# A change to a kernel

A Trainium2 kernel in raw Bass. Each change is traced through the code before it is run; then its result is given, and at the end why.

## The kernel

This version passes the check below. Parts that the changes do not touch are left out, as marked.

~~~python
import concourse.bass as bass
from concourse import mybir
from contextlib import ExitStack
N_TABLES = 26
CHUNKS = 8
SELECTED = 12
def dlrm_tower_kernel(nc, ids, ids_rows, dense, sel_tables, tables, second, w1, w2, b2, w3, out):
    f32, f32r, i32 = mybir.dt.float32, mybir.dt.float32r, mybir.dt.int32
    ACT, ALU = mybir.ActivationFunctionType, mybir.AluOpType
    P = 128
    T = ids.shape[1]
    S = len(sel_tables)
    F = S + 1 + len(tables)
    M = len(tables)
    RP = sel_tables[0].shape[0] // CHUNKS
    R = F // 2
    Q = 4
    SLOT = 32
    SB = P // Q
    U = 4
    HB = SB // U
    NS = R + 1
    NK = -(-NS // Q)
    NG = -(-M // Q)
    H1, H2 = w1.shape[2], w2.shape[2]
    C1 = H1 // P
    HH, CH = H1 // 2, C1 // 2
    BP = T * P
    TB = 4
    BY_DMA = 3
    IB = 3
    HT = 4
    RB = 2
    GB = 3
    WS = 2
    WARM = 6
    FILL = 2
    WV = -(-(NK + 1) // WS)
    LEAD = RP - RP % 16
    table_parts = [slice(0, LEAD), slice(LEAD, RP)]
    HALF = CHUNKS * P // 2
    steps = [tuple(range(i, min(i + 2, S))) for i in range(0, S, 2)]
    NSTEP = len(steps)
    def step_of(i):
        return [n for n in range(NSTEP) if i in steps[n]][0]
    def group(q):
        return range(Q * q, min(Q * q + Q, M))
    def moved(t):
        return (t, "moved", None)
    groups = [(t, q) for t in (0, 1) for q in range(NG)]
    AFTER = [max(0, min(n - 1, NG)) for n in range(NSTEP + 1)]
    turns = groups + [moved(0)]
    for t in range(1, T - 1):
        turns += [(t + 1, 0), (t + 1, 1), (t - 1, None), (t + 1, 2), moved(t)] + [(t + 1, q) for q in range(3, NG)]
    turns += [(T - 2, None), moved(T - 1), (T - 1, 0, None), (T - 1, 1, None)]
    def turns_after(n):
        return turns[AFTER[n]:AFTER[n + 1]]
    bank_of = [4 + n % 2 if n < AFTER[-1] else 3 + (n - AFTER[-1] + 1) % 3 for n in range(len(turns))]
    def user_before(n):
        return max([m for m in range(n) if bank_of[m] == bank_of[n]], default=None)
    def by_act(n):
        return n < AFTER[-1] or (turns[n][-1] is not None and turns[n][1] < 2)
    def act_turns(n):
        return len([m for m in range(n) if by_act(m)])
    def dve_turns(n):
        return n - act_turns(n)
    def loads(i):
        return sum(len(table_parts) if n < S else 1 for n in range(i % TB, i + 1, TB))
    def piece(i):
        return slice(WS * (i - S), min(WS * (i - S + 1), NK + 1))
    def by_dve(n, c):
        return (CHUNKS - 1) * n + c + 1
    def used(n, c):
        return CHUNKS * n + c + 1
    with ExitStack() as ctx:
        def sb(name, shape, dt=f32):
            return ctx.enter_context(nc.sbuf_tensor(name, shape, dt))
        def sem(name):
            return ctx.enter_context(nc.semaphore(name))
        ids_sb = sb("ids_sb", [P, T, M], i32)
        ids_short_rows = nc.dram_tensor("ids_short_rows", [S, BP], mybir.dt.int16).ap()
# ... lines 82 to 84 left out
        feats = sb("feats", [P, T, SB, Q, SLOT])
# ... lines 86 to 92 left out
        onehots = sb("onehots", [P, CHUNKS, 2, BP], f32r)
# ... lines 94 to 98 left out
        dense_hi = sb("dense_hi", [P, T, P], f32r)
        dense_lo = sb("dense_lo", [P, T, P], f32r)
        picked = [sb(f"picked{i}", [P, NK, Q, SB]) for i in range(2)]
        sampled = [ids_bc[i][:, 0, :].rearrange("p (k n) -> p k n", k=NK) for i in range(2)]
        pairs_hi = [sb(f"pairs_hi{i}", [P, NK, P], f32r) for i in range(2)]
        ids_f = pairs_hi[0][0:S].rearrange("p k n -> p (k n)")
        pairs_lo = [sb(f"pairs_lo{i}", [P, NK, P], f32r) for i in range(2)]
        spare = onehots[:].rearrange("p c e n -> p (c e n)")[:, 0:2 * (NK + 1) * H1]
        w1_hi, w1_lo = (spare.rearrange("p (v k n) -> p v k n", v=2, n=H1)[:, v] for v in (0, 1))
        w2_hi = sb("w2_hi", [P, C1, H2], f32r)
        w2_lo = sb("w2_lo", [P, C1, H2], f32r)
        w3_bc = sb("w3_bc", [P, H2])
        b2_sb = sb("b2_sb", [2, H2])
        b2_hi = sb("b2_hi", [2, H2], f32r)
        b2_rows = sb("b2_rows", [2, H2], f32r)
# ... lines 114 to 119 left out
        y = sb("y", [P, T])
        y_rows = h2w3[0:T, 0:P]
        second_sb = sb("second_sb", [P, Q, NK], i32)
        second_of = sb("second_of", [P, NK, Q], i32)
        banks = ctx.enter_context(nc.psum_tensor("banks", [P, 8, H1], f32))
        l1_ps, l2_ps = banks[:, 6, :], banks[:, 7, :]
        l2_last = banks[:, 2, :]
        def bank(n, k):
            return banks[:, 2 * (n % 2) + k, :]
        def tr_ps(n):
            return banks[:, bank_of[n], :].rearrange("p (c n) -> p c n", n=P)
        def gram_ps(u):
            return banks[:, u % GB, 0:HB * SLOT].rearrange("p (i g) -> p i g", g=SLOT)
        def l1_half(e):
            return l1_ps[:, 0:HH] if e == 0 else banks[:, 1, 0:HH]
        def tab_part(i, part):
            return (tab_lo if part else tab_hi)[i % HT][0:RP, :, :]
        def onehot(n, c):
            return onehots[0:RP, c, 0:len(steps[n]), :]
        def ids_of(n):
            return (ids_bc[n % 2] if n < BY_DMA else ids_bc_h[n % IB])[:, 0:len(steps[n]), :]
        def landed(n):
            return 16 * sum(len(steps[m]) for m in range(n, BY_DMA - 1, -IB))
# ... lines 143 to 160 left out
        hi_ready = sem("hi_ready")
        lo_ready = sem("lo_ready")
        onehot_by_dve = sem("onehot_by_dve")
        distance_ready = sem("distance_ready")
        onehot_by_act = sem("onehot_by_act")
        onehot_used = sem("onehot_used")
        selected_copied = sem("selected_copied")
        zeroed = sem("zeroed")
        ident_ready = sem("ident_ready")
        pads_ready = sem("pads_ready")
        transposed = sem("transposed")
        turn_by_act = sem("turn_by_act")
        turn_by_dve = sem("turn_by_dve")
# ... lines 174 to 183 left out
        picked_by_dve = sem("picked_by_dve")
# ... lines 185 to 195 left out
        def turn_views(t, q):
            w = len(group(q))
            src = tr_ps(turns.index((t, q)))[:, 0:w, :].rearrange("p f n -> p n f")
            dst = feats[:, t, :, :, S + 1 + Q * q:S + 1 + Q * q + w].rearrange("p i s f -> p (i s) f")
            return src, dst
        def picked_views(t, h, which):
            src = gram_ps(U * t + h)[:, :, R * which:R * which + NS].rearrange("p i g -> p g i")
            dst = picked[t % 2][:, :, :, HB * h:HB * (h + 1)]
            return src, dst.rearrange("p k j i -> p (k j) i")[:, 0:NS, :]
        def moved_view(t):
            return tr_ps(turns.index(moved(t)))
        block = ctx.enter_context(nc.Block())
        @block.sync
        def _(sp):
            sp.dma_start(ids_i, ids_rows).then_inc(ids_rows_loaded, 16)
            for i in range(S + WV + 1):
                if i >= TB:
                    sp.wait_ge(lo_ready, i - TB + 1)
                if i < S:
                    src = sel_tables[i].rearrange("(p c) d -> p (c d)", c=CHUNKS)
                    if i == 0:
                        part = table_parts[0]
                        sp.dma_start(stage[0][part, 0:HALF], src[part, 0:HALF]).then_inc(half_loaded, 16)
                        sp.dma_start(stage[0][part, HALF:], src[part, HALF:]).then_inc(stage_loaded[0], 16)
                    else:
                        for part in table_parts:
                            sp.dma_start(stage[i % TB][part, :], src[part, :]).then_inc(stage_loaded[i % TB], 16)
                else:
                    src = w1[:, piece(i), :] if i < S + WV else w2
                    src = src.rearrange("p c n -> p (c n)")
                    sp.dma_start(stage[i % TB][:, 0:src.shape[1]], src).then_inc(stage_loaded[i % TB], 16)
                if i == 1:
                    sp.wait_ge(ids_short, 1)
# ... lines 229 to 255 left out
        def _(pe):
            def warm_up(count):
                for _ in range(count):
                    nc.tensor.transpose(banks[:, 4, 0:P], ident[:], ident[:])
            def spread_ids(n):
                if n == 0:
                    pe.wait_ge(ids_float, 1)
                    pe.wait_ge(ident_r_ready, 1)
                else:
                    pe.wait_ge(ids_copied, n)
                if n == 1:
                    pe.wait_ge(second_ids_copied, 1)
                for k, i in enumerate(steps[n]):
                    last = nc.tensor.matmul(banks[:, 6 + k, :], ident_r[:, i:i + 1].to_broadcast([S, P]), ids_f,
                                            start=True, stop=True)
                last.then_inc(ids_spread, 1)
            def select_first():
                pe.wait_ge(half_hi_ready, 1)
                for c in range(CHUNKS):
                    if c == CHUNKS // 2:
                        pe.wait_ge(hi_ready, 1)
                        spread_ids(1)
                    if c < CHUNKS - 1:
                        pe.wait_ge(onehot_by_dve, by_dve(0, c))
                    else:
                        pe.wait_ge(onehot_by_act, 1)
                    nc.tensor.matmul(bank(0, 0), tab_part(0, 0)[:, c, :], onehots[0:RP, c, 0, :], start=(c == 0),
                                     stop=False)
                    if c < CHUNKS - 1:
                        warm_up(FILL)
                for k, part in ((1, 0), (0, 1), (1, 1)):
                    if part == 0:
                        pe.wait_ge(hi_ready, k + 1)
                    else:
                        pe.wait_ge(lo_ready, k + 1)
                    for c in range(CHUNKS):
                        last = nc.tensor.matmul(bank(0, k), tab_part(k, part)[:, c, :], onehots[0:RP, c, k, :],
                                                start=(part == 0 and c == 0), stop=(part == 1 and c == CHUNKS - 1))
                        if (k, part) == (1, 1):
                            last.then_inc(onehot_used, 1)
            def select_step(n):
                pe.wait_ge(hi_ready, steps[n][-1] + 1)
                pe.wait_ge(lo_ready, steps[n][-1] + 1)
                if n >= 2:
                    pe.wait_ge(selected_copied, n - 1)
                for c in range(CHUNKS):
                    if c < CHUNKS - 1:
                        pe.wait_ge(onehot_by_dve, by_dve(n, c))
                    else:
                        pe.wait_ge(onehot_by_act, n + 1)
                    for k, i in enumerate(steps[n]):
                        for part in (0, 1):
                            last = nc.tensor.matmul(bank(n, k), tab_part(i, part)[:, c, :], onehots[0:RP, c, k, :],
                                                    start=(c == 0 and part == 0),
                                                    stop=(c == CHUNKS - 1 and part == 1))
                    last.then_inc(onehot_used, 1)
            def free_turn(n):
                before = user_before(n)
                if before is None:
                    if bank_of[n] == 3:
                        pe.wait_ge(selected_copied, NSTEP)
                elif by_act(before):
                    pe.wait_ge(turn_by_act, act_turns(before + 1))
                else:
                    pe.wait_ge(turn_by_dve, dve_turns(before + 1))
            def transpose_group(t, q):
                n = turns.index((t, q))
                pe.wait_ge(gathered[t][q], 16 * len(group(q)))
                free_turn(n)
                for c, m in enumerate(group(q)):
                    last = nc.tensor.transpose(tr_ps(n)[:, c, :], rows[:, t % RB, m, :], ident[:])
                last.then_inc(transposed, 1)
            def gram(t, h):
                u = U * t + h
                if u == 0:
                    pe.wait_ge(selected_copied, NSTEP)
                    pe.wait_ge(dense_copied, 1)
                if h == 0:
                    turned = [turns.index((t, q)) for q in range(NG)]
                    pe.wait_ge(turn_by_act, max(act_turns(n + 1) for n in turned if by_act(n)))
                    if t >= 1:
                        pe.wait_ge(turn_by_dve, max(dve_turns(n + 1) for n in turned if not by_act(n)))
                if u >= GB:
                    pe.wait_ge(picked_by_dve, u - GB + 1)
                for i in range(HB):
                    for s in range(Q):
                        x = feats[:, t, HB * h + i, s, 0:F]
                        last = nc.tensor.matmul(gram_ps(u)[SLOT * s:SLOT * s + F, i, 0:F], x, x, start=True, stop=True)
                last.then_inc(gram_done, 1)
            def move_picked(t):
                n = turns.index(moved(t))
                pe.wait_ge(sampled_ready, t + 1)
                free_turn(n)
                for k in range(NK):
                    last = nc.tensor.transpose(tr_ps(n)[:, k, :], sampled[t % 2][:, k, :], ident[:])
                last.then_inc(transposed, 1)
            def dense_products(t, acc, cols):
                nc.tensor.matmul(acc, dense_hi[:, t, :], w1_hi[:, 0, cols], start=True, stop=False)
                nc.tensor.matmul(acc, dense_hi[:, t, :], w1_lo[:, 0, cols], start=False, stop=False)
                nc.tensor.matmul(acc, dense_lo[:, t, :], w1_hi[:, 0, cols], start=False, stop=False)
            def layer1_dense(t):
                if t == 0:
                    pe.wait_ge(ids_copied, BY_DMA)
                    pe.wait_ge(dense_lo_ready, 1)
                    pe.wait_ge(lo_ready, S + 1)
                else:
                    pe.wait_ge(h1_ready, t)
                dense_products(t, l1_ps, slice(0, H1))
            def layer1_hi(t, ks):
                pe.wait_ge(pairs_hi_ready, t + 1)
                for k in ks:
                    if t == 0:
                        pe.wait_ge(lo_ready, S + k // WS + 1)
                    x = pairs_hi[t % 2][:, k - 1, :]
                    nc.tensor.matmul(l1_ps, x, w1_hi[:, k, :], start=False, stop=False)
                    nc.tensor.matmul(l1_ps, x, w1_lo[:, k, :], start=False, stop=False)
            def layer1_lo(t):
                pe.wait_ge(turn_by_dve, dve_turns(turns.index(moved(t)) + 1))
                for k in range(1, NK + 1):
                    last = nc.tensor.matmul(l1_ps, pairs_lo[t % 2][:, k - 1, :], w1_hi[:, k, :], start=False,
                                            stop=(k == NK))
                last.then_inc(layer1_done, 1)
            def transpose_hidden(t):
                n = turns.index((t, None))
                pe.wait_ge(h1_ready, t + 1)
                free_turn(n)
                for c in range(C1):
                    last = nc.tensor.transpose(tr_ps(n)[:, c, :], h1[t % 2][:, P * c:P * (c + 1)], ident[:])
                last.then_inc(transposed, 1)
            def layer2_start(t, acc):
                if t == 0:
                    pe.wait_ge(bias_ready, 1)
                    pe.wait_ge(ones_ready, 1)
                    pe.wait_ge(lo_ready, S + WV + 1)
                elif t < T - 1:
                    pe.wait_ge(y_ready, t)
                else:
                    pe.wait_ge(picked_by_dve, U * t + 3)
                nc.tensor.matmul(acc, ones[:], b2_rows[:], start=True, stop=False)
            def layer2_hi(t, acc, pieces=range(C1)):
                pe.wait_ge(h1T_hi_ready, t + (1 if pieces[0] == 0 else 2))
                for c in pieces:
                    nc.tensor.matmul(acc, h1T_hi[t % 2][:, c, :], w2_hi[:, c, :], start=False, stop=False)
                    nc.tensor.matmul(acc, h1T_hi[t % 2][:, c, :], w2_lo[:, c, :], start=False, stop=False)
            def layer2_lo(t, acc, pieces=range(C1)):
                n = turns.index((t, None) if t < T - 1 else (t, 0 if pieces[0] == 0 else 1, None))
                pe.wait_ge(turn_by_dve, dve_turns(n + 1))
                for c in pieces:
                    last = nc.tensor.matmul(acc, h1T_lo[t % 2][:, c, :], w2_hi[:, c, :], start=False,
                                            stop=(c == C1 - 1))
                if pieces[-1] == C1 - 1:
                    last.then_inc(layer2_done, 1)
            def layer2(t):
                layer2_start(t, l2_ps[:, 0:H2])
                layer2_hi(t, l2_ps[:, 0:H2])
                layer2_lo(t, l2_ps[:, 0:H2])
            def last_layer1_dense():
                pe.wait_ge(h1_ready, T - 1)
                dense_products(T - 1, l1_half(0), slice(0, HH))
                pe.wait_ge(picked_by_dve, U * (T - 1) + 2)
                dense_products(T - 1, l1_half(1), slice(HH, H1))
            def last_layer1_hi(e):
                pe.wait_ge(pairs_hi_ready, T)
                cols = slice(HH * e, HH * (e + 1))
                for k in range(1, NK + 1):
                    x = pairs_hi[(T - 1) % 2][:, k - 1, :]
                    nc.tensor.matmul(l1_half(e), x, w1_hi[:, k, cols], start=False, stop=False)
                    nc.tensor.matmul(l1_half(e), x, w1_lo[:, k, cols], start=False, stop=False)
            def last_layer1_lo(e):
                pe.wait_ge(turn_by_dve, dve_turns(turns.index(moved(T - 1)) + 1))
                cols = slice(HH * e, HH * (e + 1))
                for k in range(1, NK + 1):
                    last = nc.tensor.matmul(l1_half(e), pairs_lo[(T - 1) % 2][:, k - 1, :], w1_hi[:, k, cols],
                                            start=False, stop=(k == NK))
                last.then_inc(layer1_done, 1)
            def last_transpose_hidden(e):
                n = turns.index((T - 1, e, None))
                pe.wait_ge(h1_ready, T + e)
                free_turn(n)
                for c in range(CH):
                    at = HH * e + P * c
                    last = nc.tensor.transpose(tr_ps(n)[:, c, :], h1[(T - 1) % 2][:, at:at + P], ident[:])
                last.then_inc(transposed, 1)
            pe.wait_ge(ident_ready, 1)
            warm_up(WARM)
            spread_ids(0)
            warm_up(WARM)
            for n in range(NSTEP):
                if n == 0:
                    select_first()
                else:
                    select_step(n)
                if n + 2 < BY_DMA:
                    spread_ids(n + 2)
                for t, q in turns_after(n):
                    transpose_group(t, q)
            transpose_group(1, 0)
            transpose_group(1, 1)
            gram(0, 0)
            transpose_group(1, 2)
            gram(0, 1)
            transpose_group(1, 3)
            gram(0, 2)
            layer1_dense(0)
            gram(0, 3)
            for t in range(1, T):
                gram(t, 0)
                if t == 1:
                    move_picked(0)
                layer1_hi(t - 1, range(1, 3))
                gram(t, 1)
# ... lines 467 to 496 left out
            pe.wait_ge(y_ready, T)
            nc.tensor.matmul(l1_ps[0:T, 0:P], y[:], ident[:], start=True, stop=True).then_inc(y_turned, 1)
        @block.scalar
        def _(act):
            def copy_ids(n):
                act.wait_ge(ids_spread, n + 1)
                if n >= 2:
                    act.wait_ge(onehot_by_dve, by_dve(n - 2, CHUNKS - 2))
                    act.wait_ge(onehot_by_act, n - 1)
                w = 1 if n == 0 else len(steps[n])
                nc.scalar.activation(ids_of(n)[:, 0:w, :], banks[:, 6:6 + w, :], ACT.Copy).then_inc(ids_copied, 1)
            def load_ids(n):
                act.wait_ge(ids_kept, 16)
                if n >= BY_DMA + IB:
                    act.wait_ge(onehot_by_dve, by_dve(n - IB, CHUNKS - 2))
                    act.wait_ge(distance_ready, n - IB + 1)
                for k, i in enumerate(steps[n]):
                    act.dma_start(ids_bc_h[n % IB][:, k, :], ids_short_rows[i, :].partition_broadcast(P)).then_inc(
                        ids_landed[n % IB], 16)
            def make_hi(i):
                act.wait_ge(stage_loaded[i % TB], 16 * loads(i))
                if i == S + WV:
                    nc.scalar.activation(w2_hi[:].rearrange("p c n -> p (c n)"), stage[i % TB][:],
                                         ACT.Copy).then_inc(hi_ready, 1)
                    return
                if i >= S:
                    act.wait_ge(onehot_used, used(NSTEP - 1, CHUNKS - 1))
                    dst = w1_hi[:, piece(i), :].rearrange("p k n -> p (k n)")
                    nc.scalar.activation(dst, stage[i % TB][:, 0:dst.shape[1]], ACT.Copy).then_inc(hi_ready, 1)
                    return
                if i >= HT:
                    act.wait_ge(onehot_used, used(step_of(i - HT), CHUNKS - 1))
                src = stage[i % TB][0:RP, :].rearrange("p (c d) -> p c d", d=P)
                first = CHUNKS // 2 if i == 0 else 0
                nc.scalar.activation(tab_part(i, 0)[:, first:, :], src[:, first:, :], ACT.Copy).then_inc(hi_ready, 1)
            def make_first_half_hi():
                act.wait_ge(half_loaded, 16 * len(table_parts))
                src = stage[0][0:RP, :].rearrange("p (c d) -> p c d", d=P)
                nc.scalar.activation(tab_part(0, 0)[:, 0:CHUNKS // 2, :], src[:, 0:CHUNKS // 2, :],
                                     ACT.Copy).then_inc(half_hi_ready, 1)
            def make_distance(n):
                if n == 0:
                    act.wait_ge(row_numbers, 2)
                    act.wait_ge(second_ids_copied, 1)
                else:
                    act.wait_ge(onehot_by_act, n)
                if n < BY_DMA:
                    act.wait_ge(ids_copied, n + 1)
                else:
                    act.wait_ge(ids_landed[n % IB], landed(n))
                nc.scalar.activation(distance[0:RP, 0:len(steps[n]), :], ids_of(n)[0:RP], ACT.Abs, scale=-1.0,
                                     bias=row_of[:, CHUNKS - 1:CHUNKS]).then_inc(distance_ready, 1)
            def make_last_onehot(n):
                act.wait_ge(distance_ready, n + 1)
                if n >= 1:
                    act.wait_ge(onehot_used, used(n - 1, CHUNKS - 1))
                nc.scalar.activation(onehot(n, CHUNKS - 1), distance[0:RP, 0:len(steps[n]), :], ACT.Relu, scale=-1.0,
                                     bias=1.0).then_inc(onehot_by_act, 1)
            def copy_selected(n):
                act.wait_ge(onehot_used, used(n, CHUNKS - 1))
                w, first = len(steps[n]), steps[n][0]
                src = banks[:, 2 * (n % 2):2 * (n % 2) + w, :].rearrange("p f n -> p n f")
                dst = feats[:, :, :, :, first:first + w].rearrange("p t i s f -> p (t i s) f")
                nc.scalar.activation(dst, src, ACT.Copy).then_inc(selected_copied, 1)
            def hidden_hi(t, e=None):
                n = turns.index((t, None) if e is None else (t, e, None))
                pieces = slice(0, C1) if e is None else slice(CH * e, CH * (e + 1))
                act.wait_ge(transposed, n + 1)
                if t >= 2:
                    act.wait_ge(layer2_done, t - 1)
                dst = h1T_hi[t % 2][:, pieces, :]
                nc.scalar.activation(dst, tr_ps(n)[:, 0:dst.shape[1], :], ACT.Copy).then_inc(h1T_hi_ready, 1)
            def copy_turn(t, q):
                n = turns.index((t, q))
                if not by_act(n):
                    return
                act.wait_ge(transposed, n + 1)
                src, dst = turn_views(t, q)
                nc.scalar.activation(dst, src, ACT.Copy).then_inc(turn_by_act, 1)
            def copy_picked(t, h):
                act.wait_ge(gram_done, U * t + h + 1)
                if t >= 2:
                    act.wait_ge(sampled_ready, t - 1)
                src, dst = picked_views(t, h, 0)
                nc.scalar.activation(dst, src, ACT.Copy).then_inc(picked_by_act, 1)
            def split_hi(t):
                act.wait_ge(transposed, turns.index(moved(t)) + 1)
                if t >= 2:
                    act.wait_ge(layer1_done, t - 1)
                nc.scalar.activation(pairs_hi[t % 2][:], moved_view(t), ACT.Copy).then_inc(pairs_hi_ready, 1)
            def copy_dense():
                act.wait_ge(dense_loaded, 16)
                nc.scalar.activation(feats[:, :, :, :, S].rearrange("p t i s -> p (t i s)"),
                                     dense_sb[:].rearrange("p t n -> p (t n)"), ACT.Copy).then_inc(dense_copied, 1)
                nc.scalar.activation(dense_hi[:].rearrange("d t (s i) -> d t s i", s=Q),
                                     dense_sb[:].rearrange("d t (i s) -> d t s i", s=Q), ACT.Copy).then_inc(
                    dense_hi_ready, 1)
            def prepare_bias():
                act.wait_ge(small_loaded, 32)
                nc.scalar.activation(b2_hi[:], b2_sb[:], ACT.Copy).then_inc(bias_hi_ready, 1)
                nc.scalar.activation(ones[:], ident[0:2, :], ACT.Relu, scale=0.0, bias=1.0).then_inc(ones_ready, 1)
            def relu1(t):
                act.wait_ge(layer1_done, t + 1)
                if t >= 2:
                    act.wait_ge(transposed, turns.index((t - 2, None)) + 1)
                nc.scalar.activation(h1[t % 2], l1_ps, ACT.Relu).then_inc(h1_ready, 1)
            def last_relu1(e):
                act.wait_ge(layer1_done, T + e)
                if e == 0:
                    act.wait_ge(transposed, turns.index((T - 3, None)) + 1)
                nc.scalar.activation(h1[(T - 1) % 2][:, HH * e:HH * (e + 1)], l1_half(e), ACT.Relu).then_inc(
                    h1_ready, 1)
            act.dma_start(ids_sb[:], ids).then_inc(ids_loaded, 16)
            last_rows, part = sel_tables[0].rearrange("(p c) d -> p (c d)", c=CHUNKS), table_parts[1]
            act.dma_start(stage[0][part, 0:HALF], last_rows[part, 0:HALF]).then_inc(half_loaded, 16)
            act.dma_start(stage[0][part, HALF:], last_rows[part, HALF:]).then_inc(stage_loaded[0], 16)
            copy_ids(0)
            make_first_half_hi()
# ... lines 615 to 632 left out
                if n == 4:
                    copy_dense()
                for t, q in turns_after(n - 1):
                    copy_turn(t, q)
                if n + 1 < NSTEP:
                    make_distance(n + 1)
            copy_selected(NSTEP - 1)
            for t, q in turns_after(NSTEP - 1):
                copy_turn(t, q)
            copy_turn(1, 0)
            copy_turn(1, 1)
            make_hi(S)
            copy_picked(0, 0)
            copy_picked(0, 1)
            make_hi(S + 1)
            copy_picked(0, 2)
            copy_picked(0, 3)
            make_hi(S + 2)
            split_hi(0)
            for v in range(3, WV + 1):
                make_hi(S + v)
            prepare_bias()
            for t in range(1, T):
# ... lines 656 to 673 left out
        def _(dve):
            def make_lo(i):
                dve.wait_ge(hi_ready, i + 1)
                if i == S + WV:
                    nc.vector.tensor_tensor(w2_lo[:].rearrange("p c n -> p (c n)"), stage[i % TB][:],
                                            w2_hi[:].rearrange("p c n -> p (c n)").bitcast(f32),
                                            ALU.subtract).then_inc(lo_ready, 1)
                    return
                if i >= S:
                    hi = w1_hi[:, piece(i), :].rearrange("p k n -> p (k n)")
                    lo = w1_lo[:, piece(i), :].rearrange("p k n -> p (k n)")
                    nc.vector.tensor_tensor(lo, stage[i % TB][:, 0:hi.shape[1]], hi.bitcast(f32),
                                            ALU.subtract).then_inc(lo_ready, 1)
                    return
                if i >= HT:
                    dve.wait_ge(onehot_used, used(step_of(i - HT), CHUNKS - 1))
                src = stage[i % TB][0:RP, :].rearrange("p (c d) -> p c d", d=P)
                nc.vector.tensor_tensor(tab_part(i, 1), src, tab_part(i, 0).bitcast(f32), ALU.subtract).then_inc(
                    lo_ready, 1)
            def make_onehots(n):
                if n < BY_DMA:
                    dve.wait_ge(ids_copied, n + 1)
                else:
                    dve.wait_ge(ids_landed[n % IB], landed(n))
                if n == 0:
                    dve.wait_ge(second_ids_copied, 1)
                for c in range(CHUNKS - 1):
                    if n >= 1:
                        dve.wait_ge(onehot_used, used(n - 1, c))
                    nc.vector.tensor_scalar(onehot(n, c), ids_of(n)[0:RP], row_of[:, c:c + 1], None,
                                            ALU.is_equal).then_inc(onehot_by_dve, 1)
            def copy_turn(t, q):
                n = turns.index((t, q))
                if by_act(n):
                    return
                dve.wait_ge(transposed, n + 1)
                src, dst = turn_views(t, q)
                nc.vector.tensor_copy(dst, src).then_inc(turn_by_dve, 1)
            def copy_picked(t, h):
                if t + h == 0:
                    dve.wait_ge(second_ready, 1)
                dve.wait_ge(picked_by_act, U * t + h + 1)
                src, dst = picked_views(t, h, 1)
                at = second_of[:].rearrange("p k j -> p (k j)")[:, 0:NS]
                nc.vector.copy_predicated(dst, at.unsqueeze(2).to_broadcast(list(src.shape)), src).then_inc(
                    picked_by_dve, 1)
            def order_by_sample(t):
                if t == 0:
                    dve.wait_ge(pads_ready, 1)
                    dve.wait_ge(onehot_used, used(NSTEP - 1, CHUNKS - 1))
                if t >= 2:
                    dve.wait_ge(transposed, turns.index(moved(t - 2)) + 1)
                dve.wait_ge(picked_by_dve, U * (t + 1))
                nc.vector.transpose(sampled[t % 2].rearrange("p k n -> p (k n)"),
                                    picked[t % 2][:].rearrange("p k j i -> p (k j i)")).then_inc(sampled_ready, 1)
            def split_lo(t):
                dve.wait_ge(pairs_hi_ready, t + 1)
                if t >= 2:
                    dve.wait_ge(layer1_done, t - 1)
                nc.vector.tensor_tensor(pairs_lo[t % 2][:], moved_view(t), pairs_hi[t % 2][:].bitcast(f32),
                                        ALU.subtract).then_inc(turn_by_dve, 1)
            def hidden_lo(t, e=None):
                n = turns.index((t, None) if e is None else (t, e, None))
                pieces = slice(0, C1) if e is None else slice(CH * e, CH * (e + 1))
                dve.wait_ge(h1T_hi_ready, t + 1 + (e or 0))
                if t >= 2:
                    dve.wait_ge(layer2_done, t - 1)
                dst, hi = h1T_lo[t % 2][:, pieces, :], h1T_hi[t % 2][:, pieces, :]
                nc.vector.tensor_tensor(dst, tr_ps(n)[:, 0:dst.shape[1], :], hi.bitcast(f32),
                                        ALU.subtract).then_inc(turn_by_dve, 1)
            def finish(t):
                if t == 0:
                    dve.wait_ge(small_loaded, 32)
                else:
                    dve.wait_ge(y_ready, t)
                dve.wait_ge(layer2_done, t + 1)
                acc = l2_ps if t < T - 1 else l2_last
                nc.vector.scalar_tensor_tensor(h2w3, acc[:, 0:H2], 0.0, w3_bc[:], ALU.max, ALU.mult,
                                               accum_out=y[:, t:t + 1]).then_inc(y_ready, 1)
# ... lines 753 to 755 left out
            nc.vector.tensor_copy(ident_r[:], ident[0:S, 0:S]).then_inc(ident_r_ready, 1)
            nc.vector.tensor_scalar(minus_lower[:], ident[0:2, 1:2], -1.0, None, ALU.mult).then_inc(lower_ready, 1)
            dve.wait_ge(ids_rows_loaded, 16)
            nc.vector.tensor_copy(ids_f, ids_i).then_inc(ids_float, 1)
            nc.vector.tensor_copy(ids_h, ids_i).then_inc(ids_short, 1)
            dve.wait_ge(ids_spread, 1)
            nc.vector.tensor_copy(ids_bc[0][:, 1, :], banks[:, 7, :]).then_inc(second_ids_copied, 1)
            dve.wait_ge(row_numbers, 2)
            make_onehots(0)
# ... lines 765 to 770 left out
            for i in range(2):
                last = nc.vector.memset(picked[i][:, NK - 1, 2:Q, :], 1.0)
            last.then_inc(pads_ready, 1)
            dve.wait_ge(second_loaded, 16)
            nc.vector.tensor_copy(second_of[:], second_sb[:].rearrange("p j k -> p k j")).then_inc(second_ready, 1)
            dve.wait_ge(dense_hi_ready, 1)
            nc.vector.tensor_tensor(dense_lo[:].rearrange("d t (s i) -> d t s i", s=Q),
                                    dense_sb[:].rearrange("d t (i s) -> d t s i", s=Q),
                                    dense_hi[:].bitcast(f32).rearrange("d t (s i) -> d t s i", s=Q),
                                    ALU.subtract).then_inc(dense_lo_ready, 1)
            make_lo(S)
            copy_picked(0, 0)
            copy_turn(1, 2)
            copy_picked(0, 1)
            copy_turn(1, 3)
            make_lo(S + 1)
            copy_picked(0, 2)
            copy_picked(0, 3)
            order_by_sample(0)
            make_lo(S + 2)
            split_lo(0)
            for v in range(3, WV + 1):
                make_lo(S + v)
            dve.wait_ge(bias_hi_ready, 1)
            dve.wait_ge(lower_ready, 1)
            nc.vector.scalar_tensor_tensor(b2_rows[:], b2_hi[:].bitcast(f32), minus_lower[:, 0:1], b2_sb[:], ALU.mult,
# ... lines 797 to 818 left out
            nc.vector.tensor_copy(y_rows.rearrange("t (i s) -> t s i", s=Q),
                                  l1_ps[0:T, 0:P].rearrange("t (s i) -> t s i", s=Q)).then_inc(y_rows_ready, 1)
def kernel(**inputs):
    import numpy as np
# ... lines 823 to 825 left out
    P, F, Q = 128, N_TABLES + 1, 4
    nc = bacc.Bacc("TRN2", target_bir_lowering=False, num_devices=1)
    arrays = {}
    def give(name, a):
        a = np.ascontiguousarray(a)
        arrays[f"in_{name}"] = a
        return nc.dram_tensor(f"in_{name}", a.shape, mybir.dt.from_np(a.dtype), kind="ExternalInput").ap()
    ids = np.asarray(inputs["ids"])
    B = ids.shape[0]
# ... lines 835 to 844 left out
    R = F // 2
    NK = -(-(R + 1) // Q)
# ... lines 847 to 866 left out
    out = nc.dram_tensor("out_0", (B, 1), mybir.dt.float32, kind="ExternalOutput").ap()
# ... lines 868 to 872 left out
~~~

## The check

Each version is built for the chip and then run in the instruction-level simulator with its race detector on. The run must end, and the outputs must be finite and agree with the reference within bounds. A version can fail by a data race, a semaphore race, a deadlock, NaN or inf, wrong values, a read of memory that it has not written, or a refusal by the build. The simulator fills memory that was never written with NaN and refuses most reads of bytes that still belong to an earlier tile.

## Change 1, to the kernel above

~~~diff
--- before.py
+++ after.py
@@ -53,6 +53,9 @@
     for t in range(1, T - 1):
         turns += [(t + 1, 0), (t + 1, 1), (t - 1, None), (t + 1, 2), moved(t)] + [(t + 1, q) for q in range(3, NG)]
     turns += [(T - 2, None), moved(T - 1), (T - 1, 0, None), (T - 1, 1, None)]
+    HN = BP // 2
+    LAST = NSTEP - 1
+    SECOND = [slice(2 * j, 2 * j + 2) for j in range(U)]
     def turns_after(n):
         return turns[AFTER[n]:AFTER[n + 1]]
     bank_of = [4 + n % 2 if n < AFTER[-1] else 3 + (n - AFTER[-1] + 1) % 3 for n in range(len(turns))]
@@ -103,8 +106,12 @@
         pairs_hi = [sb(f"pairs_hi{i}", [P, NK, P], f32r) for i in range(2)]
         ids_f = pairs_hi[0][0:S].rearrange("p k n -> p (k n)")
         pairs_lo = [sb(f"pairs_lo{i}", [P, NK, P], f32r) for i in range(2)]
-        spare = onehots[:].rearrange("p c e n -> p (c e n)")[:, 0:2 * (NK + 1) * H1]
-        w1_hi, w1_lo = (spare.rearrange("p (v k n) -> p v k n", v=2, n=H1)[:, v] for v in (0, 1))
+        w1_room = onehots[:].rearrange("p c e n -> p (c e n)")
+        def w1_piece(v, part):
+            w = H1 * len(range(NK + 1)[piece(S + v)])
+            return w1_room[:, 2 * WS * H1 * v + w * part:2 * WS * H1 * v + w * (part + 1)]
+        def w1_at(part, k, cols=slice(0, H1)):
+            return w1_piece(k // WS, part).rearrange("p (k n) -> p k n", n=H1)[:, k % WS, cols]
         w2_hi = sb("w2_hi", [P, C1, H2], f32r)
         w2_lo = sb("w2_lo", [P, C1, H2], f32r)
         w3_bc = sb("w3_bc", [P, H2])
@@ -129,7 +136,10 @@
         def tr_ps(n):
             return banks[:, bank_of[n], :].rearrange("p (c n) -> p c n", n=P)
         def gram_ps(u):
-            return banks[:, u % GB, 0:HB * SLOT].rearrange("p (i g) -> p i g", g=SLOT)
+            n = u % 2 if u < U else (u - U) % GB
+            return banks[:, n, 0:HB * SLOT].rearrange("p (i g) -> p i g", g=SLOT)
+        def user_of_gram_bank_before(u):
+            return u - 2 if u < U + 2 else None if u == U + 2 else u - GB
         def l1_half(e):
             return l1_ps[:, 0:HH] if e == 0 else banks[:, 1, 0:HH]
         def tab_part(i, part):
@@ -164,6 +174,7 @@
         distance_ready = sem("distance_ready")
         onehot_by_act = sem("onehot_by_act")
         onehot_used = sem("onehot_used")
+        second_used = sem("second_used")
         selected_copied = sem("selected_copied")
         zeroed = sem("zeroed")
         ident_ready = sem("ident_ready")
@@ -309,11 +320,30 @@
                                                     start=(c == 0 and part == 0),
                                                     stop=(c == CHUNKS - 1 and part == 1))
                     last.then_inc(onehot_used, 1)
+            def select_half(e, chunks=slice(0, CHUNKS)):
+                n, cols = LAST, slice(HN * e, HN * (e + 1))
+                if e == 0:
+                    pe.wait_ge(hi_ready, S)
+                    pe.wait_ge(lo_ready, S)
+                    pe.wait_ge(selected_copied, n - 1)
+                for c in range(CHUNKS)[chunks]:
+                    if e == 0 and c < CHUNKS - 1:
+                        pe.wait_ge(onehot_by_dve, by_dve(n, c))
+                    elif e == 0:
+                        pe.wait_ge(onehot_by_act, n + 1)
+                    else:
+                        pe.wait_ge(selected_copied, NSTEP)
+                    for k, i in enumerate(steps[n]):
+                        for part in (0, 1):
+                            last = nc.tensor.matmul(bank(n, k)[:, cols], tab_part(i, part)[:, c, :],
+                                                    onehots[0:RP, c, k, cols], start=(c == 0 and part == 0),
+                                                    stop=(c == CHUNKS - 1 and part == 1))
+                    last.then_inc(onehot_used if e == 0 else second_used, 1)
             def free_turn(n):
                 before = user_before(n)
                 if before is None:
                     if bank_of[n] == 3:
-                        pe.wait_ge(selected_copied, NSTEP)
+                        pe.wait_ge(selected_copied, NSTEP + 1)
                 elif by_act(before):
                     pe.wait_ge(turn_by_act, act_turns(before + 1))
                 else:
@@ -335,8 +365,11 @@
                     pe.wait_ge(turn_by_act, max(act_turns(n + 1) for n in turned if by_act(n)))
                     if t >= 1:
                         pe.wait_ge(turn_by_dve, max(dve_turns(n + 1) for n in turned if not by_act(n)))
-                if u >= GB:
-                    pe.wait_ge(picked_by_dve, u - GB + 1)
+                before = user_of_gram_bank_before(u)
+                if before is None:
+                    pe.wait_ge(selected_copied, NSTEP + 1)
+                elif before >= 0:
+                    pe.wait_ge(picked_by_dve, before + 1)
                 for i in range(HB):
                     for s in range(Q):
                         x = feats[:, t, HB * h + i, s, 0:F]
@@ -350,9 +383,9 @@
                     last = nc.tensor.transpose(tr_ps(n)[:, k, :], sampled[t % 2][:, k, :], ident[:])
                 last.then_inc(transposed, 1)
             def dense_products(t, acc, cols):
-                nc.tensor.matmul(acc, dense_hi[:, t, :], w1_hi[:, 0, cols], start=True, stop=False)
-                nc.tensor.matmul(acc, dense_hi[:, t, :], w1_lo[:, 0, cols], start=False, stop=False)
-                nc.tensor.matmul(acc, dense_lo[:, t, :], w1_hi[:, 0, cols], start=False, stop=False)
+                nc.tensor.matmul(acc, dense_hi[:, t, :], w1_at(0, 0, cols), start=True, stop=False)
+                nc.tensor.matmul(acc, dense_hi[:, t, :], w1_at(1, 0, cols), start=False, stop=False)
+                nc.tensor.matmul(acc, dense_lo[:, t, :], w1_at(0, 0, cols), start=False, stop=False)
             def layer1_dense(t):
                 if t == 0:
                     pe.wait_ge(ids_copied, BY_DMA)
@@ -367,12 +400,12 @@
                     if t == 0:
                         pe.wait_ge(lo_ready, S + k // WS + 1)
                     x = pairs_hi[t % 2][:, k - 1, :]
-                    nc.tensor.matmul(l1_ps, x, w1_hi[:, k, :], start=False, stop=False)
-                    nc.tensor.matmul(l1_ps, x, w1_lo[:, k, :], start=False, stop=False)
+                    nc.tensor.matmul(l1_ps, x, w1_at(0, k), start=False, stop=False)
+                    nc.tensor.matmul(l1_ps, x, w1_at(1, k), start=False, stop=False)
             def layer1_lo(t):
                 pe.wait_ge(turn_by_dve, dve_turns(turns.index(moved(t)) + 1))
                 for k in range(1, NK + 1):
-                    last = nc.tensor.matmul(l1_ps, pairs_lo[t % 2][:, k - 1, :], w1_hi[:, k, :], start=False,
+                    last = nc.tensor.matmul(l1_ps, pairs_lo[t % 2][:, k - 1, :], w1_at(0, k), start=False,
                                             stop=(k == NK))
                 last.then_inc(layer1_done, 1)
             def transpose_hidden(t):
@@ -419,13 +452,13 @@
                 cols = slice(HH * e, HH * (e + 1))
                 for k in range(1, NK + 1):
                     x = pairs_hi[(T - 1) % 2][:, k - 1, :]
-                    nc.tensor.matmul(l1_half(e), x, w1_hi[:, k, cols], start=False, stop=False)
-                    nc.tensor.matmul(l1_half(e), x, w1_lo[:, k, cols], start=False, stop=False)
+                    nc.tensor.matmul(l1_half(e), x, w1_at(0, k, cols), start=False, stop=False)
+                    nc.tensor.matmul(l1_half(e), x, w1_at(1, k, cols), start=False, stop=False)
             def last_layer1_lo(e):
                 pe.wait_ge(turn_by_dve, dve_turns(turns.index(moved(T - 1)) + 1))
                 cols = slice(HH * e, HH * (e + 1))
                 for k in range(1, NK + 1):
-                    last = nc.tensor.matmul(l1_half(e), pairs_lo[(T - 1) % 2][:, k - 1, :], w1_hi[:, k, cols],
+                    last = nc.tensor.matmul(l1_half(e), pairs_lo[(T - 1) % 2][:, k - 1, :], w1_at(0, k, cols),
                                             start=False, stop=(k == NK))
                 last.then_inc(layer1_done, 1)
             def last_transpose_hidden(e):
@@ -443,6 +476,8 @@
             for n in range(NSTEP):
                 if n == 0:
                     select_first()
+                elif n == LAST:
+                    select_half(0)
                 else:
                     select_step(n)
                 if n + 2 < BY_DMA:
@@ -451,13 +486,14 @@
                     transpose_group(t, q)
             transpose_group(1, 0)
             transpose_group(1, 1)
-            gram(0, 0)
-            transpose_group(1, 2)
-            gram(0, 1)
-            transpose_group(1, 3)
-            gram(0, 2)
+            for h in range(U):
+                select_half(1, SECOND[h])
+                if h == 1:
+                    transpose_group(1, 2)
+                if h == 3:
+                    transpose_group(1, 3)
+                gram(0, h)
             layer1_dense(0)
-            gram(0, 3)
             for t in range(1, T):
                 gram(t, 0)
                 if t == 1:
@@ -520,8 +556,8 @@
                                          ACT.Copy).then_inc(hi_ready, 1)
                     return
                 if i >= S:
-                    act.wait_ge(onehot_used, used(NSTEP - 1, CHUNKS - 1))
-                    dst = w1_hi[:, piece(i), :].rearrange("p k n -> p (k n)")
+                    act.wait_ge(second_used, min(WS * (i - S) + WS, NK + 1))
+                    dst = w1_piece(i - S, 0)
                     nc.scalar.activation(dst, stage[i % TB][:, 0:dst.shape[1]], ACT.Copy).then_inc(hi_ready, 1)
                     return
                 if i >= HT:
@@ -552,11 +588,15 @@
                     act.wait_ge(onehot_used, used(n - 1, CHUNKS - 1))
                 nc.scalar.activation(onehot(n, CHUNKS - 1), distance[0:RP, 0:len(steps[n]), :], ACT.Relu, scale=-1.0,
                                      bias=1.0).then_inc(onehot_by_act, 1)
-            def copy_selected(n):
-                act.wait_ge(onehot_used, used(n, CHUNKS - 1))
+            def copy_selected(n, e=None):
+                if e is None or e == 0:
+                    act.wait_ge(onehot_used, used(n, CHUNKS - 1))
+                else:
+                    act.wait_ge(second_used, CHUNKS)
                 w, first = len(steps[n]), steps[n][0]
-                src = banks[:, 2 * (n % 2):2 * (n % 2) + w, :].rearrange("p f n -> p n f")
-                dst = feats[:, :, :, :, first:first + w].rearrange("p t i s f -> p (t i s) f")
+                cols = slice(0, BP) if e is None else slice(HN * e, HN * (e + 1))
+                src = banks[:, 2 * (n % 2):2 * (n % 2) + w, cols].rearrange("p f n -> p n f")
+                dst = feats[:, :, :, :, first:first + w].rearrange("p t i s f -> p (t i s) f")[:, cols, :]
                 nc.scalar.activation(dst, src, ACT.Copy).then_inc(selected_copied, 1)
             def hidden_hi(t, e=None):
                 n = turns.index((t, None) if e is None else (t, e, None))
@@ -636,17 +676,18 @@
                     copy_turn(t, q)
                 if n + 1 < NSTEP:
                     make_distance(n + 1)
-            copy_selected(NSTEP - 1)
+            copy_selected(LAST, 0)
             for t, q in turns_after(NSTEP - 1):
                 copy_turn(t, q)
             copy_turn(1, 0)
             copy_turn(1, 1)
-            make_hi(S)
             copy_picked(0, 0)
             copy_picked(0, 1)
+            make_hi(S)
+            copy_picked(0, 2)
+            copy_selected(LAST, 1)
+            copy_picked(0, 3)
             make_hi(S + 1)
-            copy_picked(0, 2)
-            copy_picked(0, 3)
             make_hi(S + 2)
             split_hi(0)
             for v in range(3, WV + 1):
@@ -680,8 +721,7 @@
                                             ALU.subtract).then_inc(lo_ready, 1)
                     return
                 if i >= S:
-                    hi = w1_hi[:, piece(i), :].rearrange("p k n -> p (k n)")
-                    lo = w1_lo[:, piece(i), :].rearrange("p k n -> p (k n)")
+                    hi, lo = w1_piece(i - S, 0), w1_piece(i - S, 1)
                     nc.vector.tensor_tensor(lo, stage[i % TB][:, 0:hi.shape[1]], hi.bitcast(f32),
                                             ALU.subtract).then_inc(lo_ready, 1)
                     return
@@ -720,7 +760,7 @@
             def order_by_sample(t):
                 if t == 0:
                     dve.wait_ge(pads_ready, 1)
-                    dve.wait_ge(onehot_used, used(NSTEP - 1, CHUNKS - 1))
+                    dve.wait_ge(onehot_used, used(BY_DMA - 1, CHUNKS - 1))
                 if t >= 2:
                     dve.wait_ge(transposed, turns.index(moved(t - 2)) + 1)
                 dve.wait_ge(picked_by_dve, U * (t + 1))
@@ -778,15 +818,15 @@
                                     dense_sb[:].rearrange("d t (i s) -> d t s i", s=Q),
                                     dense_hi[:].bitcast(f32).rearrange("d t (s i) -> d t s i", s=Q),
                                     ALU.subtract).then_inc(dense_lo_ready, 1)
-            make_lo(S)
             copy_picked(0, 0)
             copy_turn(1, 2)
             copy_picked(0, 1)
+            make_lo(S)
+            copy_picked(0, 2)
             copy_turn(1, 3)
-            make_lo(S + 1)
-            copy_picked(0, 2)
             copy_picked(0, 3)
             order_by_sample(0)
+            make_lo(S + 1)
             make_lo(S + 2)
             split_lo(0)
             for v in range(3, WV + 1):
~~~

### Trace

1. The diff in order.
- New constants: `HN` = BP // 2, `LAST` = NSTEP - 1, `SECOND` (chunk pairs).
- `w1_hi`/`w1_lo` become `w1_piece`/`w1_at` over `onehots`.
- `gram_ps` cycles banks 0,1 for u < U, then 0,1,2; `user_of_gram_bank_before` is added.
- New semaphore `second_used`.
- `select_half(e, chunks)` splits the last step's columns in banks 2 and 3.
- `free_turn`: the bank 3 wait rises to `NSTEP + 1`.
- `gram`: new bank waits.
- Layer 1 matmuls read `w1_at`.
- The PE main program puts `select_half(1, SECOND[h])` between the grams and the transposes of group 1.
- ACT: `make_hi` waits `second_used`; `copy_selected` gets halves; its program is reordered.
- DVE: `make_lo` uses pieces, `order_by_sample` waits an earlier step, its program is reordered.

2. Sizes. `N_TABLES` 26 and `SELECTED` 12 give S = 12, M = 14, F = 27, R = 13, NS = 14, NK = 4, NG = 4, NSTEP = 6, LAST = 5. `tr_ps` holds four 128-column blocks in one bank, so H1 = 512. `copy_ids` copies H1-wide banks to BP-wide rows, so BP = 512, T = 4 and HN = 256. WV = ceil(5/2) = 3.

3. Do the w1 pieces fall on onehot chunks already used? Chunk c spans 2·512 = 1024 elements. Piece v starts at 2048v: v = 0 covers 0..2047 (chunks 0,1), v = 1 covers 2048..4095 (chunks 2,3), and v = 2 with width 512 covers 4096..5119 (chunk 4). `act.wait_ge(second_used, min(WS * (i - S) + WS, NK + 1))` gives 2, 4, 5. The first half read every chunk earlier on the same PE queue, and the Trainium skill's TensorE page states that matmuls complete in program order. The low part follows through `dve.wait_ge(hi_ready, i + 1)`. Closed.

4. Are `w1_at` indices right? k = 0..3 reads pieces 0 and 1 with k % 2; k = 4 reads piece 2 at index 0, width 512. `w1_piece` is what ACT and DVE write, under the same offsets. Closed.

5. PSUM for `select_half`. n = 5 gives `bank(5, k)` = banks 2 and 3. The e = 0 products end; ACT copies columns 0..255; only at `pe.wait_ge(selected_copied, NSTEP)` (6) does e = 1 begin in the same banks. So the e = 1 `start` flag, which clears the bank's written bits as the skill's PSUM page says, cannot harm an open sum of e = 0. The five copies of steps 0..4 plus `copy_selected(LAST, 0)` make 6. `copy_selected(LAST, 1)` makes 7. Columns 0..255 are t = 0 and 1, so `gram(0, h)` needs only the first half.

6. Which turns meet the changed `free_turn` wait? `AFTER[-1]` = min(5, 4) = 4. The turns begin (0,0)..(0,3) at 0..3, then (1,0)..(1,3) at 4..7. `bank_of` for 0..3 is 4,5,4,5. For n ≥ 4 it is 3 + (n - 3) % 3: n = 4 → 4, n = 5 → 5, n = 6 → 3, n = 7 → 4. So turn 6, which is (1,2), is the first in bank 3, and `user_before(6)` is None. It takes `pe.wait_ge(selected_copied, NSTEP + 1)`, a wait for 7.

7. Can 7 arrive there? The PE program, run by hand:
- `transpose_group(1, 0)` and `(1, 1)` in banks 4 and 5.
- h = 0: `select_half(1, slice(0, 2))`, then `gram(0, 0)`; `second_used` reaches 2.
- h = 1: `select_half(1, slice(2, 4))`, `second_used` reaches 4; then `transpose_group(1, 2)`, whose `free_turn(6)` waits for `selected_copied` ≥ 7.

The seventh increment belongs to `copy_selected(LAST, 1)`, which waits `act.wait_ge(second_used, CHUNKS)`, that is 8. Chunks 4..7 are issued at h = 2 and h = 3, after that wait in the same PE stream. The value stays at 4.

8. Could ACT reach the copy by another way? ACT order is `copy_picked(0, 0)`, `copy_picked(0, 1)`, `make_hi(S)`, `copy_picked(0, 2)`, `copy_selected(LAST, 1)`. `copy_picked(0, 1)` waits `gram_done` 2, and `gram(0, 1)` also follows the stuck `transpose_group(1, 2)`. So ACT stops even earlier. Nothing else printed increments `selected_copied`, and its count of one per step agrees with the passing code's wait of NSTEP. The cycle is PE on `selected_copied` 7, ACT on `gram_done` 2, and both need PE to move on.

9. Remaining places, gram banks. u = 0..3 use 0,1,0,1; u = 4 → bank 0 after u = 2; u = 5 → bank 1 after u = 3; u = 6 → bank 2, None, waits 7; from u = 7 on, u - 3. The map is consistent. At the end, u = 12..15 now sit in banks 2,0,1,2, where before they were 0,1,2,0. `last_layer1_dense` still waits `picked_by_dve` 14 before it writes bank 1, held by u = 14; `layer2_start` waits 15 before bank 2, held by u = 15. Whether another wait covers these depends on PE lines 467 to 496, which are left out. This is a possible race, reached only later.

10. `order_by_sample(0)` now waits `used(2, 7)`: `sampled` lies in `ids_bc`, and `ids_of` uses that only for n < `BY_DMA` = 3. PE's completed use of step 2's onehots implies they were built from it. Closed.

11. Weighing. The deadlock of steps 6 to 8 holds on every schedule, since it rests on PE program order and semaphore totals alone. The late bank mismatch is only possible and cannot be met first. The forecast is that the run stops with PE waiting in `free_turn` for turn (1,2), and ACT and DVE waiting behind it.

Verdict before the run: it deadlocks (chance of passing: 2 in 100).

### Result

The version deadlocked.

~~~text
DeadlockException: Deadlock detected!
simulate(): machine quiescent with 47 timeline(s) still parked — deadlock:
  core 0 I-100: parked on SemWait { wait: SyncWait { sync_type: semaphore, id: 172, ant_name: Some("y_rows_ready"), wait_mode: sem_ge_imm, wait_value: Some(1), wait_reg: None }, receive_overhead_ns: 0 }
  core 0 I-1588: parked on SemWait { wait: SyncWait { sync_type: semaphore, id: 159, ant_name: Some("gram_done"), wait_mode: sem_ge_imm, wait_value: Some(2), wait_reg: None }, receive_overhead_ns: 8 }
  core 0 I-1823: parked on SemWait { wait: SyncWait { sync_type: semaphore, id: 149, ant_name: Some("transposed"), wait_mode: sem_ge_imm, wait_value: Some(7), wait_reg: None }, receive_overhead_ns: 7 }
  core 0 I-269: parked on SemWait { wait: SyncWait { sync_type: semaphore, id: 149, ant_name: Some("transposed"), wait_mode: sem_ge_imm, wait_value: Some(7), wait_reg: None }, receive_overhead_ns: 8 }
[cut]
~~~

## Trying a fix

Steps 7 and 8 found it: `gram_done` 2 is ACT's `copy_picked(0, 1)`, and `transposed` 7 is the unissued turn (1,2); the message is cut before any `selected_copied` line. Turn (1,2) must follow chunks 6 and 7. Step 9's late bank shift is mended in the gram map too.

~~~diff
--- before.py
+++ after.py
@@ -137,8 +137,8 @@
             return banks[:, bank_of[n], :].rearrange("p (c n) -> p c n", n=P)
         def gram_ps(u):
-            n = u % 2 if u < U else (u - U) % GB
+            n = u % 2 if u < U else u % GB
             return banks[:, n, 0:HB * SLOT].rearrange("p (i g) -> p i g", g=SLOT)
         def user_of_gram_bank_before(u):
-            return u - 2 if u < U + 2 else None if u == U + 2 else u - GB
+            return u - 2 if u < U else u - 1 if u == U else None if u == U + 1 else u - GB
         def l1_half(e):
             return l1_ps[:, 0:HH] if e == 0 else banks[:, 1, 0:HH]
@@ -489,7 +489,6 @@
             for h in range(U):
                 select_half(1, SECOND[h])
-                if h == 1:
+                if h == 3:
                     transpose_group(1, 2)
-                if h == 3:
                     transpose_group(1, 3)
                 gram(0, h)
~~~

With all eight chunks issued and `gram(0, 2)` needing only `picked_by_dve` 1, ACT reaches `copy_selected(LAST, 1)` and frees bank 3; DVE then passes turn (1,2). Grams 12 to 15 return to banks 0, 1, 2, 0, so the waits for 14 and 15 fit again. New: gram 4 waits for `picked_by_dve` 4, which nothing behind it feeds. Left-out lines may still hide a fault, but a pass is likely. Chance of passing: 85 in 100.

The patched version passed the check.

The run confirms that the deadlock is gone; no chip ran it. The patch cures the fault: turn (1,2) now follows the last chunks. It gives up that transpose's place between the chunk pairs of the second selection half. "must follow chunks 6 and 7" holds only while turn 6 has bank 3; `bank_of` could give it bank 4 instead. The gram map was not tested alone, so its need is unproven.

## Why change 1 failed

The rule comes from the code: a wait is met only if the increments it counts do not depend on work behind that wait in the same stream.

In the first kernel the same `bank_of` was safe: all selection matmuls preceded the transposes of turns (1,0) to (1,3), and the wait was for `NSTEP` copies.

A chip would hang too, since the cycle is in the program; the Trainium skill's page on debugging hangs lists unsatisfiable semaphore waits as a cause.

The trace in hindsight. The forecast was right, and steps 6 to 8 decided it.

Step 2's sizes (T, H1) are inferred, since the shape lines are left out. Step 8's count of one copy per step leans on the partly unprinted ACT loop.

Step 9's doubt is not settled by either result: the failing run stops earlier, and the patched version no longer has the shifted banks. Recounted, the shift put u = 13, 14, 15 in banks 0, 1, 2, while the waits for 14 and 15 release u = 13 and u = 14.

To carry over. When work is split and part of it is moved later in an engine's stream, check for each wait that now stands before the moved part, raised or not, that the increments it counts do not depend on instructions issued after it on that same engine.
